# A change to a kernel

A Trainium2 kernel in raw Bass. Each change is traced through the code before it is run; then its result is given, and at the end why.

## The inputs

The reference program's inputs, by name, type and shape:

~~~text
x: float32 [6250, 256]
src: int32 [206250]
dst: int32 [206250]
L0_gnn_W: float32 [256, 256]
L0_gnn_att_src: float32 [4, 64]
L0_gnn_att_dst: float32 [4, 64]
L0_gnn_bias: float32 [256]
L0_ffn_ln_w: float32 [256]
L0_ffn_ln_b: float32 [256]
L0_ffn_W: float32 [256, 256]
L0_ffn_b: float32 [256]
~~~

## The kernel

This version passes the check below. Parts that the changes do not touch are left out, as marked.

~~~python
import itertools
import concourse.bass as bass
from concourse import mybir
from contextlib import ExitStack
F32 = mybir.dt.float32
I32 = mybir.dt.int32
I16 = mybir.dt.int16
U32 = mybir.dt.uint32
U16 = mybir.dt.uint16
BF16 = mybir.dt.bfloat16
ALU = mybir.AluOpType
ACT = mybir.ActivationFunctionType
AX = mybir.AxisListType
N, C, H, HID = 6250, 256, 4, 64
E_IN = 206250
P = 128
NT = -(-N // P)
NODES = P * NT
FULL = N // NT
REST = N - FULL * NT
assert FULL == P - 1
HR = HID + 1
SUMS = H * HR
ROW = SUMS + H
T = 13
STEPS = 124
CW = T * STEPS
EPAD = P * CW
E_LAST = E_IN - (P - 1) * CW
assert 0 < E_LAST <= CW
R = 4
TURNS = STEPS // R
assert TURNS * R == STEPS
L = T + 1
FLY = 6
LATE = STEPS - 5
SB = 403
NSB = EPAD // SB
assert NSB * SB == EPAD and NSB == 4 * P and CW == 4 * SB
NS = NT + 1
BATCH = [0, 2, 5, *range(10, NS + 1, 5)]
assert BATCH[-1] == NS
RL = 14
QT = 7
NQ = NT // QT
assert NQ * QT == NT
NEG = -1.0e30
SLOPE = 0.2
EPS = 1e-5
PAD_DST = 8191
ITERS = 30
CH = 2
NC = -(-NT // CH)
SHORT = NT - (NC - 1) * CH
assert CH == 2 and SHORT == 1
FT = [0, 4, 8, 14, 21, 28, 35, 42, NT]
NF = len(FT) - 1
FRONT = 3
JOIN = FT[FRONT] // CH
assert FT[FRONT] == CH * JOIN
OWN_ACT = [2, 2, 3]
assert all(b - a == QT for a, b in zip(FT[FRONT:], FT[FRONT + 1:]))
HS = 100.0
class Plan:
    def __init__(self, fetch, pace, below, share, norm, own, scale, step, mean, root, ready, every):
        n = QT
        self.at = dict(fetch=(fetch, pace, n), below=(below, 1, 1), share=(share, 1, 1), norm=(norm, 1, 1), own=(own, step, n),
                       scale=(scale, step, n), join=(scale + 1, step, n), both=(scale + 2, step, n),
                       spread=(scale + 3, step, n), mean=(mean, 1, 1), root=(root, 1, 1), ready=(ready, every, n))
    def last(self, stage):
        first, every, count = self.at[stage]
        return first + every * (count - 1)
PLANS = {FRONT: Plan(5, 1, 10, 17, 15, 22, 19, 3, 43, 48, 50, 1)}
for b in range(FRONT + 1, NF):
    q = 24 + 80 * (b - FRONT - 1)
    PLANS[b] = Plan(q, 8, q + 54, q + 62, q + 63, q + 70, q + 70, 11, q + 141, q + 148, q + 151, 3)
def due(q, stage):
    for b, plan in PLANS.items():
        first, every, count = plan.at[stage]
        i = q.n - first
        if 0 <= i < every * count and i % every == 0:
            return b, i // every
# ... lines 83 to 101 stand in the diff
        left[j] -= 1
        last[j] = q
    return made
ORDER = passes()
SEEN = {}
FORMER = []
for q, j in enumerate(ORDER):
    FORMER.append(SEEN.get(j))
    SEEN[j] = q
RT, RX, RV, G3 = 3, 5, 15, 3
assert RV % G3 == 0 and FAR0 % G3 == 0 and ALL % G3 == 0
FAR = [q >= FAR0 and q % 3 != 2 and j != NC - 1 for q, j in enumerate(ORDER)]
def tally(marks):
    return list(itertools.accumulate(int(m) for m in marks))
def ring_tally(marks, ring):
    seen, of = [0] * ring, []
    for q, m in enumerate(marks):
        seen[q % ring] += int(m)
        of.append(seen[q % ring])
    return of
NEARS = tally(not f for f in FAR)
FARS = tally(FAR)
SENT = ring_tally(FAR, RT)
TURNED = ring_tally(FAR, RX)
ROOTS = [q + 1 if q < FAR0 else FAR0 + (q - FAR0) // G3 + 1 for q in range(ALL)]
AHEAD, BEHIND = 3, 2
DONE = {q + BEHIND + 2: j for j, q in SEEN.items()}
FINISHED = {DONE[d]: n + 1 for n, d in enumerate(sorted(DONE))}
SPACED = 3
def stores():
    at, free = {}, 0
    for q, j in sorted((q, j) for j, q in SEEN.items()):
        step = q + BEHIND + 6
        if q < ALL - WIDE:
            step = max(step, free)
            free = step + SPACED
        at[step] = j
    assert len(at) == NC
    return at
STORES = stores()
class At:
    def __init__(self, n):
        self.n = n
        self.runs = 0 <= n < ALL
        if self.runs:
            self.j, self.far = ORDER[n], FAR[n]
            self.w = SHORT if self.j == NC - 1 else CH
            self.u, self.v, self.t, self.x = n % RX, n % RV, n % RT, NEARS[n] % 2
    def on(self, d):
        return At(self.n + d)
class Chain:
    def __init__(self, eng, sem):
        self.eng, self.sem, self.base, self.n, self.reg = eng, sem, 0, 0, 0
    def add(self, ins):
        self.n += 1
        return ins.then_inc(self.sem, 1)
    def mark(self):
        return self.base + self.n
    def wait(self, mark=None):
        self.eng.wait_ge(self.sem, self.reg + (self.mark() if mark is None else mark))
def turns(eng, count, body, chain=None, written=1):
    for i in range(written):
        start = chain.n if chain else 0
        body(i)
    if written == count:
        return
    if chain:
        per = chain.n - start
        chain.base, chain.n = chain.base + chain.n, 0
    with eng.Fori(written, count) as i:
        if chain:
            chain.reg = (i - written) * per
        body(i)
    if chain:
        assert chain.n == per
        chain.base, chain.n, chain.reg = chain.base + per * (count - written), 0, 0
def back(i, u, lag, ring):
    turns_back = (max(lag - u, 0) + ring - 1) // ring
    if isinstance(i, int) and i < turns_back:
        return None
    return i - turns_back, u - lag + turns_back * ring
def schedule(stages, ring):
    def body(i):
        for u in range(ring):
            for stage, lag in stages:
                at = back(i, u, lag, ring)
# ... lines 188 to 190 left out
def drain(stages, ring, steps):
    for extra in range(max(lag for _, lag in stages)):
        for stage, lag in stages:
            if lag > extra:
                k = steps + extra - lag
# ... lines 196 to 963 left out
def scan_ffn(nc, sem, res, dram, out, s_merged):
# ... lines 965 to 967 left out
    with ExitStack() as ctx:
# ... lines 969 to 972 left out
        th, h1, hs = (sb(n, [P, RT, CH * C]) for n in ("th", "h1", "hs"))
        h2, h2T = (sb(n, [P, RX, CH * C]) for n in ("h2", "h2T"))
        turned = nc.dram_tensor("turned", (RX, P, 2 * CH * C), U16).ap()
        apart = sb("apart", [P, 2, 2, QT, H])
# ... lines 977 to 980 left out
        cst = sb("cst", [P, RV, CH, 9])
        cmv = sb("cmv", [P, RV, CH, 2])
        rs = sb("rs", [P, RV, CH])
        nmean = sb("nmean", [P, NT])
        psum = ctx.enter_context(nc.psum_tensor("ps", [P, 8 * 512], F32))
        assert FT[1] * C == 2 * 512 == (FT[2] - FT[1]) * C and (FT[3] - FT[2]) * C == 3 * 512
# ... lines 987 to 1003 left out
        s_added = sem("s_added")
# ... lines 1005 to 1025 left out
        def chunk_rows(ap, j, w):
            return ap[:, j * CH:j * CH + w, :].rearrange("p a c -> p (a c)")
        def iterate(step, after):
            for q in range(ALL + after):
                step(At(q))
        def pieces(b):
            n = FT[b + 1] - FT[b]
            if b == FRONT - 1:
                return [(0, QT - n // 2, 0, n // 2), (1, QT - n // 2, n // 2, n)]
            return [(b % 2, 0, 0, n)]
        def tiles_before(b):
            return QT * (b - FRONT)
        def sync(sp):
            def own_rows(b):
                t0, t1 = FT[b:b + 2]
# ... lines 1041 to 1043 left out
                wait_count(sp, s_turned[q.u], 16 * (TURNED[q.n] - 1))
                sp.dma_start(turned[q.u, :, :], hs[:, q.t, :].bitcast(U16)).then_inc(s_sent[q.t], 16)
            def turn(q):
                sp.wait_ge(s_sent[q.t], 16 * SENT[q.n])
                wait_count(sp, s_prod, q.n + 1 - RX)
                sp.dma_start_transpose(h2T[:, q.u, :].bitcast(U16).rearrange("p (b n) -> p b n", n=2 * P),
                                       turned[q.u, :, :].rearrange("p (l c) -> (p l) c", l=2)).then_inc(s_turned[q.u], 16)
            parts = [0]
            def store(j):
                sp.wait_ge(s_fin, FINISHED[j])
                for p0, p1, t0, t1, rows in node_rows(out, j * CH, min((j + 1) * CH, NT)):
                    sp.dma_start(rows, X[p0:p1, t0:t1, :]).then_inc(s_out, 16)
                    parts[0] += 1
            sp.wait_ge(s_merged, 16)
            for b in range(FRONT + 2):
                if b == 2:
                    sp.wait_ge(s_scaled, 1)
                if b > 2:
                    sp.wait_ge(s_agg, b - 2)
                own_rows(b)
            def own_row(b, i):
                t = FT[b] + i
                sp.wait_ge(s_joined, tiles_before(b - 2) + i + 1)
                sp.dma_start(own[:, b % 2, i, :], haug.rearrange("(p i) c -> p i c", i=NT)[:, t, :]).then_inc(s_own[b], 16)
            loads = {}
            for b in range(FRONT + 2, NF):
                first, every, count = PLANS[b - 2].at["join"]
                for i in range(count):
                    loads[first + every * i + 4] = b, i
            def step(p):
                if p.runs and p.far:
                    send(p)
                q = p.on(-1)
                if q.runs and q.far:
                    turn(q)
                if p.n in loads:
                    own_row(*loads[p.n])
                if p.n in STORES:
                    store(STORES[p.n])
            iterate(step, BEHIND + 7)
            sp.wait_ge(s_out, 16 * parts[0])
        def gpsimd(pool):
            pool.wait_ge(s_merged, 16)
            ch = Chain(pool, s_pffn)
            g = nc.gpsimd
            def end_row(b, i):
                t = FT[b] + i
                wait_count(pool, s_S[t % FLY], 16 * (t // FLY))
                if i == 0 and FRONT <= b < FRONT + 2:
                    pool.wait_ge(s_scaled, FRONT)
                if i == 0 and b >= FRONT + 2:
                    pool.wait_ge(s_weighted, tiles_before(b - 1))
                n, slot, first, _ = next(piece for piece in pieces(b) if piece[2] <= i < piece[3])
                pool.indirect_dma_start(out=S[:, n, slot + i - first, :], out_offset=None, in_=sums[:, :],
                                        in_offset=bass.IndirectOffsetOnAxis(ap=end_idx[:, t:t + 1], axis=0),
                                        ).then_inc(s_S[t % FLY], 16)
            def roots(b):
                t0, t1 = FT[b:b + 2]
                pool.wait_ge(s_x1var, b + 1)
                ch.add(g.tensor_tensor(rstd[:, t0:t1], ve[:, t0:t1], half_neg[:, t0:t1], ALU.pow))
                ch.wait()
                g.tensor_tensor(nmr[:, t0:t1], rstd[:, t0:t1], nmean[:, t0:t1], ALU.mult).then_inc(s_x1root, 1)
            def own_tile(b, i):
                if i == 0:
                    pool.wait_ge(s_own[b], 16 if b < FRONT + 2 else 16 * QT)
                    pool.wait_ge(s_part, b + 1)
                o = own[:, b % 2, i, 0:SUMS].rearrange("p (h f) -> p h f", h=H)[:, :, 0:HID]
                g.tensor_tensor(o, o, part[:, b % 2, 1, i, :].unsqueeze(2).to_broadcast([P, H, HID]), ALU.mult).then_inc(s_ownt, 1)
            def add(q):
                pool.wait_ge(s_tanh, q.n + 1)
                wait_count(pool, s_silu, q.n + 1 - RT)
                pool.nop(nofuse=True)
                n = q.w * C
                g.tensor_tensor(h1[:, q.t, 0:n], chunk_rows(Hs, q.j, q.w), th[:, q.t, 0:n], ALU.add).then_inc(s_add, 1)
            def root(q, count):
                last = q.n + count - 1
                pool.wait_ge(s_ve, last + 1)
                wait_count(pool, s_aff, last + 1 - RV)
                of = slice(q.v, q.v + count)
                g.tensor_tensor(rs[:, of, :], cmv[:, of, :, 1], half_neg[:, 0:count * CH].rearrange("p (a c) -> p a c", c=CH),
# ... lines 1124 to 1132 stand in the diff
            root(At(0), 1)
# ... lines 1134 to 1145 stand in the diff
                if due(p, "root"):
                    roots(due(p, "root")[0])
                if p.runs:
                    add(p)
                if due(p, "own"):
                    own_tile(*due(p, "own"))
                q = p.on(-3)
                if 4 <= q.n < FAR0:
                    root(q, 1)
                if q.n >= FAR0 and q.n % G3 == G3 - 1:
                    root(q.on(1 - G3), G3)
            iterate(step, 3)
        def scalar(act):
            def shares(b):
                act.wait_ge(s_below, b + 1)
                n = FT[b + 1] - FT[b]
                nc.scalar.activation(share[:, b % 2, :, 0:n, :], apart[:, b % 2, :, 0:n, :], ACT.Tanh, scale=0.5).then_inc(s_share, 1)
            def own_tile(b, i):
                if i == 0:
                    act.wait_ge(s_own[b], 16)
                    act.wait_ge(s_part, b + 1)
                for h in range(H):
                    o = own[:, b % 2, i, h * HR:h * HR + HID]
                    last = nc.scalar.activation(o, o, ACT.Copy, scale=part[:, b % 2, 1, i, h:h + 1])
                return last
            def normalise(b, i):
                t = FT[b] + i
                if i == 0:
                    act.wait_ge(s_x1root, b + 1)
                last = nc.scalar.activation(Hs[:, t, :], X[:, t, :], ACT.Identity,
                                            scale=rstd[:, t:t + 1], bias=nmr[:, t:t + 1])
                if t % CH or t == NT - 1:
                    last.then_inc(s_norm, 1)
            def front_own(b):
# ... lines 1180 to 1187 stand in the diff
                act.wait_ge(s_add, q.n + 1)
                wait_count(act, s_ve, q.n + 1 - RX)
                if q.n >= RX:
                    before = q.n - RX
                    if FAR[before]:
                        act.wait_ge(s_split, FARS[before])
                    else:
                        act.wait_ge(s_xp, NEARS[before])
                nc.scalar.activation(h2[:, q.u, 0:n], h1[:, q.t, 0:n], ACT.Silu, scale=1.0 / HS).then_inc(s_silu, 1)
            def copy_t(q):
                n = q.w * C
                act.wait_ge(s_xp, NEARS[q.n])
                wait_count(act, s_prod, q.n + 1 - RX)
                nc.scalar.activation(h2T[:, q.u, 0:n], ps_x[q.x][:, 0:n], ACT.Copy).then_inc(s_h2T, 1)
            def split(q):
                act.wait_ge(s_silu, q.n + 1)
                wait_count(act, s_sent[q.t], 16 * (SENT[q.n] - 1))
                nc.scalar.activation(hs[:, q.t, :].bitcast(U16).rearrange("p (l c) -> p l c", l=2),
                                     h2[:, q.u, :].bitcast(U16).rearrange("p (c l) -> p l c", l=2), ACT.Copy).then_inc(s_split, 1)
            def tanh(q):
                n = q.w * C
                if FORMER[q.n] is None:
                    act.wait_ge(s_norm, q.j + 1)
                else:
                    act.wait_ge(s_aff, FORMER[q.n] + 1)
                wait_count(act, s_add, q.n + 1 - RT)
                act.nop(nofuse=True)
# ... lines 1215 to 1246 stand in the diff
                    tanh(p)
                q = p.on(-2)
# ... lines 1249 to 1258 stand in the diff
            dve.wait_ge(s_merged, 16)
            ch = Chain(dve, s_dffn)
            v = nc.vector
            ch.add(v.memset(cst[:, :, :, 6:8], 0.0))
            ch.add(v.memset(cst[:, :, :, 8:9], C * EPS))
            ch.wait()
            def shares(b):
                t0, t1 = FT[b:b + 2]
                i, n = b % 2, t1 - t0
                for q in range(FLY):
                    dve.wait_ge(s_S[q], 16 * ((t1 - q + FLY - 1) // FLY))
                for m, slot, i0, i1 in pieces(b):
                    gathered, alone = S[:, m, slot:slot + i1 - i0, SUMS:ROW], eself[:, t0 + i0:t0 + i1, :]
                    v.tensor_tensor(apart[:, i, 0, i0:i1, :], gathered, alone, ALU.subtract)
                    last = v.tensor_tensor(apart[:, i, 1, i0:i1, :], alone, gathered, ALU.subtract)
                last.then_inc(s_below, 1)
            def norms(b):
                i, n = b % 2, FT[b + 1] - FT[b]
                d = den[:, i, 0:n, :]
                dve.wait_ge(s_share, b + 1)
                ch.add(v.tensor_scalar(share[:, i, :, 0:n, :], share[:, i, :, 0:n, :], 1.0, None, ALU.add))
                ch.wait()
                for m, slot, i0, i1 in pieces(b):
                    ch.add(v.tensor_tensor(den[:, i, i0:i1, :], S[:, m, slot:slot + i1 - i0, HID:SUMS:HR], share[:, i, 0, i0:i1, :], ALU.mult))
                ch.wait()
                ch.add(v.tensor_tensor(d, d, share[:, i, 1, 0:n, :], ALU.add))
                ch.wait()
                ch.add(v.reciprocal(d, d))
                ch.wait()
                if b >= FRONT:
                    v.tensor_tensor(ps_part[:, i, :, :], share[:, i, 0, :, :], d, ALU.mult)
                    v.tensor_tensor(part[:, i, 1, :, :], share[:, i, 1, :, :], d, ALU.mult).then_inc(s_part, 1)
                    return
                v.tensor_tensor(part[:, i, :, 0:n, :], share[:, i, :, 0:n, :], d.unsqueeze(1).to_broadcast([P, 2, n, H]),
                                ALU.mult).then_inc(s_part, 1)
            def tile_heads(ap, width):
                return ap[:, :, 0:H * width].rearrange("p t (h f) -> p t h f", h=H)[:, :, :, 0:HID]
            def weighted(to, rows, b, a, i0, i1):
                return v.tensor_tensor(tile_heads(to, HID if a == 0 else HR), tile_heads(rows, HR),
                                       part[:, b % 2, a, i0:i1, :].unsqueeze(3).to_broadcast([P, i1 - i0, H, HID]), ALU.mult)
            def gathered(b):
                for m, slot, i0, i1 in pieces(b):
                    last = weighted(Hs[:, FT[b] + i0:FT[b] + i1, :], S[:, m, slot:slot + i1 - i0, :], b, 0, i0, i1)
                return last
            def gathered_tile(b, i):
                return v.tensor_tensor(ps_m.rearrange("p (h f) -> p h f", h=H), S[:, b % 2, i, 0:SUMS].rearrange("p (h f) -> p h f", h=H)[:, :, 0:HID],
                                       ps_part[:, b % 2, i, :].unsqueeze(2).to_broadcast([P, H, HID]), ALU.mult)
            def joined(b, i):
                to = ps_m.rearrange("p (h f) -> p h f", h=H)
                return v.tensor_tensor(to, to, own[:, b % 2, i, 0:SUMS].rearrange("p (h f) -> p h f", h=H)[:, :, 0:HID], ALU.add)
            def own_rows(b, i0, i1):
                o = own[:, b % 2, i0:i1, :]
                return weighted(o, o, b, 1, i0, i1)
            def added(b, i0, i1, agg):
                xs = X[:, FT[b] + i0:FT[b] + i1, :].rearrange("p t c -> p (t c)")
                return v.scalar_tensor_tensor(out=xs, in0=agg, scalar=0.0, in1=xs, op0=ALU.max, op1=ALU.add)
            def tile_joined(b, i):
                for h in range(H):
                    c = slice(h * HR, h * HR + HID)
                    last = v.scalar_tensor_tensor(out=Hs[:, FT[b] + i, h * HID:(h + 1) * HID], in0=S[:, b % 2, i, c],
                                                  scalar=part[:, b % 2, 0, i, h:h + 1], in1=own[:, b % 2, i, c],
                                                  op0=ALU.mult, op1=ALU.add)
                return last
            def spread(b, i):
                return v.bn_stats(bst[:, FT[b] + i, :], X[:, FT[b] + i, :])
            def means(b):
                t0, t1 = FT[b:b + 2]
                for t in range(t0, t1):
                    last = v.bn_aggr(mv[:, t, :], bst[:, t, :])
                ch.add(last)
                ch.wait()
                v.tensor_scalar(nmean[:, t0:t1], mv[:, t0:t1, 0], -1.0, None, ALU.mult)
                v.tensor_scalar(ve[:, t0:t1], mv[:, t0:t1, 1], EPS, 1.0 / (HS * HS), ALU.add, ALU.mult).then_inc(s_x1var, 1)
            def all_joined(b):
                n = FT[b + 1] - FT[b]
                dve.wait_ge(s_part, b + 1)
                dve.wait_ge(s_own[b], 16)
                ch.add(own_rows(b, OWN_ACT[b], n))
                ch.wait()
                for i in range(OWN_ACT[b], n):
# ... lines 1339 to 1343 left out
            def all_added(b):
                n = FT[b + 1] - FT[b]
                if b == 0:
                    dve.wait_ge(s_scaled, 1)
                    agg = Hs[:, FT[b]:FT[b + 1], :].rearrange("p t c -> p (t c)")
# ... lines 1349 to 1351 left out
                added(b, 0, n, agg).then_inc(s_added, 1)
                dve.wait_ge(s_added, b + 1)
                for i in range(n):
                    last = spread(b, i)
                ch.add(last)
                ch.wait()
                means(b)
            def all_weighted(b):
                n = FT[b + 1] - FT[b]
                dve.wait_ge(s_part, b + 1)
                ch.add(gathered(b))
                dve.wait_ge(s_own[b], 16)
                own_rows(b, OWN_ACT[b], n).then_inc(s_scaled, 1)
            at = {}
            def later_part(q):
                if due(q, "below"):
                    shares(due(q, "below")[0])
                if due(q, "norm"):
                    norms(due(q, "norm")[0])
                if due(q, "scale"):
                    b, i = due(q, "scale")
                    if i == 0:
                        dve.wait_ge(s_part, b + 1)
                    gathered_tile(b, i).then_inc(s_weighted, 1)
                if due(q, "join"):
                    b, i = due(q, "join")
                    n = tiles_before(b) + i
                    dve.wait_ge(s_weighted, n + 1)
                    dve.wait_ge(s_ownt, n + 1)
                    joined(b, i).then_inc(s_joined, 1)
                if due(q, "both"):
                    b, i = due(q, "both")
                    n = tiles_before(b) + i
                    dve.wait_ge(s_joined, n + 1)
                    added(b, i, i + 1, ps_m).then_inc(s_taken, 1)
                if due(q, "spread"):
                    b, i = due(q, "spread")
                    dve.wait_ge(s_taken, tiles_before(b) + i + 1)
                    ch.add(spread(b, i))
                    at[b, "spread"] = ch.mark()
                if due(q, "mean"):
                    b = due(q, "mean")[0]
                    ch.wait(at[b, "spread"])
                    means(b)
            def stats(q):
                dve.wait_ge(s_silu, q.n + 1)
                wait_count(dve, s_ve, q.n + 1 - RV)
                for a in range(q.w):
                    last = v.bn_stats(cst[:, q.v, a, 0:6], h2[:, q.u, a * C:(a + 1) * C])
                last.then_inc(s_bn, 1)
            def moments(q):
                dve.wait_ge(s_bn, q.n + 1)
                if q.n >= RV:
                    dve.wait_ge(s_r, ROOTS[q.n - RV])
                dve.nop(nofuse=True)
                for a in range(q.w):
                    last = v.bn_aggr(cmv[:, q.v, a, :], cst[:, q.v, a, :])
                last.then_inc(s_ve, 1)
            def affine(q, a):
                if a == 0:
                    dve.wait_ge(s_prod, q.n + 1)
                    dve.wait_ge(s_r, ROOTS[q.n])
                if a >= q.w:
                    return
                ins = v.scalar_tensor_tensor(out=Hs[:, q.j * CH + a, :], in0=ps_g[q.u][:, a * C:(a + 1) * C],
                                             scalar=rs[:, q.v, a:a + 1], in1=b100[:, :], op0=ALU.mult, op1=ALU.add)
                if a == q.w - 1:
                    ins.then_inc(s_aff, 1)
            def final(j):
                w = SHORT if j == NC - 1 else CH
                dve.wait_ge(s_aff, SEEN[j] + 1)
                v.scalar_tensor_tensor(out=chunk_rows(X, j, w), in0=chunk_rows(Hs, j, w), scalar=1.0 / HS,
                                       in1=chunk_rows(X, j, w), op0=ALU.mult, op1=ALU.add).then_inc(s_fin, 1)
            def spread_of(q):
                stats(q)
                moments(q)
            shares(0)
            norms(0)
            all_joined(0)
            shares(1)
            all_added(0)
            norms(1)
            all_weighted(1)
            shares(2)
# ... lines 1436 to 1452 stand in the diff
                    affine(lag, 0)
                if leads:
                    moments(lead)
                if lags:
                    affine(lag, 1)
                if p.n in DONE:
                    final(DONE[p.n])
            iterate(step, BEHIND + 2)
        def tensor(pe):
            def heads(ap, width):
                return ap[:, 0:H * width].rearrange("p (h f) -> p h f", h=H)[:, :, 0:HID]
            def add_own(b):
                pe.wait_ge(s_scaled, b + 1)
                pe.wait_ge(s_ownw, b + 1)
                for j in range(FT[b + 1] - FT[b]):
                    to = heads(ps_sum[b][:, j * C:(j + 1) * C], HID)
                    nc.tensor.matmul(to, ident[:, :], heads(Hs[:, FT[b] + j, :], HID), start=True, stop=False)
# ... lines 1470 to 1477 stand in the diff
                    last = nc.tensor.transpose(ps_x[q.x][:, n * P:(n + 1) * P], h2[:, q.u, n * P:(n + 1) * P], ident[:, :])
                last.then_inc(s_xp, 1)
            def product(q):
                if q.n in (1, 2):
                    pe.wait_ge(s_added, q.n + 1)
                if q.far:
                    pe.wait_ge(s_turned[q.u], 16 * TURNED[q.n])
                else:
                    pe.wait_ge(s_h2T, NEARS[q.n])
                wait_count(pe, s_aff, q.n + 1 - RX)
                for a in range(q.w):
                    for k in range(2):
                        last = nc.tensor.matmul(ps_g[q.u][:, a * C:(a + 1) * C], h2T[:, q.u, (a * 2 + k) * P:(a * 2 + k + 1) * P],
# ... lines 1491 to 1499 stand in the diff
            transposes(At(3))
# ... lines 1501 to 1509 stand in the diff
            iterate(step, 4)
        return sync, gpsimd, scalar, vector, tensor
def kernel(x, src, dst, L0_gnn_W, L0_gnn_att_src, L0_gnn_att_dst, L0_gnn_bias,
           L0_ffn_ln_w, L0_ffn_ln_b, L0_ffn_W, L0_ffn_b):
    import numpy as np
    import concourse.bacc as bacc
    from concourse.bass_utils import run_bass_kernel_spmd
    arrays = {
        "x": x, "src": src, "dst": dst, "gnn_W": L0_gnn_W, "att_src": L0_gnn_att_src,
        "att_dst": L0_gnn_att_dst, "gnn_bias": L0_gnn_bias, "ln_w": L0_ffn_ln_w, "ln_b": L0_ffn_ln_b,
        "ffn_W": L0_ffn_W, "ffn_b": L0_ffn_b,
    }
    arrays = {n: np.ascontiguousarray(a) for n, a in arrays.items()}
    arrays["src"] = arrays["src"].view(np.uint32)
    nc = bacc.Bacc("TRN2", target_bir_lowering=False, num_devices=1)
    args = [nc.dram_tensor(n, a.shape, mybir.dt.from_np(a.dtype), kind="ExternalInput").ap() for n, a in arrays.items()]
    out = nc.dram_tensor("out", (N, C), F32, kind="ExternalOutput").ap()
    build(nc, *args, out)
    return run_bass_kernel_spmd(nc, [arrays], core_ids=[0]).results[0]["out"]
~~~

## The check

Each version is built for the chip and then run in the instruction-level simulator with its race detector on. The run must end, and the outputs must be finite and agree with the reference within bounds. A version can fail by a data race, a semaphore race, a deadlock, NaN or inf, wrong values, a read of memory that it has not written, or a refusal by the build. The simulator fills memory that was never written with NaN and refuses most reads of bytes that still belong to an earlier tile.

## Change 1, to the kernel above

~~~diff
--- before.py
+++ after.py
@@ -83,19 +83,21 @@
     return None
 def ready_at(j):
     t = min(CH * j + CH, NT) - 1
+    if t < FT[FRONT - 1]:
+        return 0
     if t < FT[FRONT]:
-        return 0
+        return THIRD
     b = (t - FT[FRONT]) // QT + FRONT
     first, every, _ = PLANS[b].at["ready"]
     return first + every * (t - FT[b]) + 1
 ALL = ITERS * NC
 FAR0, EARLY = 54, 60
-APART, WIDE = JOIN, 10
+ROUND, APART, WIDE, THIRD = FT[FRONT - 1] // CH, JOIN, 10, 6
 FAVOUR = 8
 def passes():
     left, last, made = [ITERS] * NC, [-ALL] * NC, []
     for q in range(ALL):
-        apart = APART if q < EARLY else WIDE
+        apart = ROUND if q < THIRD else APART if q < EARLY else WIDE
         free = [j for j in range(NC) if left[j] and ready_at(j) <= q and q - last[j] >= apart]
         j = max(free, key=lambda j: (left[j] - FAVOUR * (j < WIDE), -last[j], -j))
         made.append(j)
@@ -1124,9 +1126,8 @@
                                 ALU.pow).then_inc(s_r, 1)
             for b in range(FRONT):
                 for i in range(FT[b + 1] - FT[b]):
-                    if (b, i) == (2, 5):
-                        roots(0)
                     end_row(b, i)
+            roots(0)
             add(At(0))
             add(At(1))
             roots(1)
@@ -1134,12 +1135,13 @@
             root(At(1), 1)
             add(At(2))
             add(At(3))
+            add(At(4))
             roots(2)
             root(At(2), 1)
             root(At(3), 1)
-            add(At(4))
+            add(At(5))
             def step(p):
-                if p.n < 5:
+                if p.n < 6:
                     return
                 if due(p, "fetch"):
                     end_row(*due(p, "fetch"))
@@ -1180,8 +1182,8 @@
                 for i in range(OWN_ACT[b]):
                     last = own_tile(b, i)
                 last.then_inc(s_ownw, 1)
-            def front_rows(b):
-                for i in range(FT[b + 1] - FT[b]):
+            def front_rows(b, chunk):
+                for i in range(CH * chunk, CH * (chunk + 1)):
                     normalise(b, i)
             def silu(q):
                 n = q.w * C
@@ -1215,32 +1217,38 @@
                 nc.scalar.activation(th[:, q.t, 0:n], chunk_rows(Hs, q.j, q.w), ACT.Tanh, scale=1.0 / HS).then_inc(s_tanh, 1)
             act.wait_ge(s_merged, 16)
             nc.scalar.activation(spare[:, :], half_neg[:, 0:1], ACT.Silu)
-            for b in range(2):
-                shares(b)
-                front_own(b)
-            front_rows(0)
+            shares(0)
+            front_own(0)
+            shares(1)
+            front_own(1)
+            front_rows(0, 0)
             tanh(At(0))
+            shares(2)
+            front_rows(0, 1)
             tanh(At(1))
-            shares(2)
             silu(At(0))
             silu(At(1))
             front_own(2)
-            front_rows(1)
-            tanh(At(2))
-            tanh(At(3))
             copy_t(At(0))
             copy_t(At(1))
+            front_rows(1, 0)
+            tanh(At(2))
+            front_rows(1, 1)
+            tanh(At(3))
+            tanh(At(4))
             silu(At(2))
             silu(At(3))
             copy_t(At(2))
             copy_t(At(3))
-            front_rows(2)
-            tanh(At(4))
+            tanh(At(5))
+            silu(At(4))
             def step(p):
-                if p.n < 5:
+                if p.n <= 5:
                     return
                 if due(p, "share"):
                     shares(due(p, "share")[0])
+                if THIRD <= p.n < THIRD + JOIN - ROUND:
+                    front_rows(FRONT - 1, p.n - THIRD)
                 if due(p, "ready"):
                     normalise(*due(p, "ready"))
                 if p.runs:
@@ -1249,10 +1257,10 @@
                 if q.runs and q.far:
                     split(q)
                 q = p.on(-1)
-                if q.runs:
+                if q.n > 4 and q.runs:
                     silu(q)
                 q = p.on(-3)
-                if 4 <= q.n < ALL and not q.far:
+                if 3 < q.n < ALL and not q.far:
                     copy_t(q)
             iterate(step, 3)
         def vector(dve):
@@ -1436,17 +1444,21 @@
             norms(2)
             all_weighted(2)
             all_added(1)
-            for q in range(2):
-                spread_of(At(q))
+            spread_of(At(0))
+            spread_of(At(1))
             all_added(2)
-            for q in range(2, 4):
-                spread_of(At(q))
+            for a in range(CH):
+                affine(At(0), a)
+            for a in range(CH):
+                affine(At(1), a)
+            spread_of(At(2))
+            spread_of(At(3))
             def step(p):
                 lead = p.on(AHEAD)
                 later_part(p)
-                leads = 4 <= lead.n < ALL
+                leads = 3 < lead.n < ALL
                 lag = p if p.n < FAR0 else p.on(-BEHIND)
-                lags = p.n < FAR0 or FAR0 <= lag.n < ALL
+                lags = 1 < p.n < FAR0 or FAR0 <= lag.n < ALL
                 if leads:
                     stats(lead)
                 if lags:
@@ -1470,8 +1482,6 @@
                     last = nc.tensor.matmul(to, ident[:, :], heads(own[:, b % 2, j, :], HR), start=False, stop=True)
                 last.then_inc(s_agg, 1)
             def transposes(q):
-                if q.n == 0:
-                    pe.wait_ge(s_added, 1)
                 pe.wait_ge(s_silu, q.n + 1)
                 wait_count(pe, s_h2T, NEARS[q.n] - 2)
                 for n in range(q.w * 2):
@@ -1491,9 +1501,9 @@
                                                 WT[:, k, :], start=(k == 0), stop=(k == 1))
                 last.then_inc(s_prod, 1)
             add_own(1)
-            add_own(2)
             transposes(At(0))
             transposes(At(1))
+            add_own(2)
             product(At(0))
             product(At(1))
             transposes(At(2))
@@ -1501,9 +1511,9 @@
             product(At(2))
             product(At(3))
             def step(p):
-                if 4 <= p.n < ALL and not p.far:
+                if 3 < p.n < ALL and not p.far:
                     transposes(p)
-                if 4 + 2 <= p.n < FAR0 + 2:
+                if 3 + 2 < p.n < FAR0 + 2:
                     product(p.on(-2))
                 if p.n >= FAR0 + 4:
                     product(p.on(-4))
~~~

### Trace

1. The diff, hunk by hunk.
 - Order: `ready_at`, `ROUND` = 8//2 = 4, `THIRD` = 6. It changes ORDER, FORMER and the slot-to-chunk map.
 - GpSimd prologue: `roots(0)` goes after all front `end_row`s, `add(At(4))` and `add(At(5))` are in the prologue, and the step guard changes from `p.n < 5` to `p.n < 6`. It touches s_S, s_x1root, s_add, h1.
 - ScalarE: `front_rows(b, chunk)`, with shares, tanh, silu and copies reordered. It touches Hs, th, h2, h2T, s_norm, s_tanh, s_silu, s_h2T.
 - ScalarE step: guard `p.n <= 5`, batch 2 rows normalised at p = 6..8, silu for q.n > 4, copy for q.n > 3.
 - VectorE: `affine` of passes 0 and 1 moved ahead of `spread_of(At(2))`; `lags` starts at 2. It touches s_aff, Hs, ps_g.
 - TensorE: the `s_added` wait is removed from `transposes`, and `add_own(2)` follows `transposes(At(1))`.
 - TensorE step: bounds rewritten.

2. ORDER by hand. For q < 6 chunks 0..3 are free and apart is 4, which gives 0,1,2,3,0,1. At q=6 chunks 4,5,6 become ready and apart is 7: 4,5,6 at q=6..8, then 2 (9-2=7), 3 (10-3=7), 0 (11-4=7), 1 (12-5=7), 4 at 13. After that the cycle has period 7. Is the late order disturbed? At q=51 both orders pick 2. Chunks 0,1,2 then have 22 left and 3..6 have 23, as in the old order. 52..59 give 7,3,8,4,9,5,6,7 in both, and q=60, 61, 62 give 0,1,2 in both. The tail is therefore the old one, and `assert len(at) == NC` and the non-empty `free` are unaffected.

3. Removed wait. Does `transposes(At(0))` still follow s_added 1? It waits s_silu 1, which needs add(0), tanh(0), s_norm 1, s_x1root 1 and s_x1var 1. VectorE increments s_x1var in `means(0)`, after `dve.wait_ge(s_added, b + 1)` with b=0. The chain covers the removed wait. The PSUM layout lines are left out. `product` keeps its s_added waits of 2 and 3 for q.n 1 and 2.

4. Can the prologues block each other?
 - ScalarE `shares(2)` now follows tanh(0). VectorE finishes `all_added(0)` and `shares(2)` before it needs s_share 3, so tanh(0) is not held by it.
 - tanh(4) is chunk 0 with FORMER 0, so it waits s_aff 1. `affine(At(0), 0)` needs s_prod 1 and s_r 1, and follows `all_added(2)`. That needs `add_own(2)`, with s_scaled 3 and s_ownw 3, and `front_own(2)` precedes tanh(4) on ScalarE.
 - product(0) needs s_h2T 1, and both copies precede tanh(4).
 - root(0) and root(1) precede add(2) on GpSimd, so affine(1) has s_r 2.
 - tanh(5) waits s_aff 2 and s_add 3, both available.
 - silu(2) and silu(3) come after tanh(4), and VectorE needs them only after affine(1). No cycle appears.

5. Batch 2 rows. At p=6, 7, 8 `front_rows(2, 0..2)` normalises t=8..13, and s_norm reaches 5, 6, 7. tanh(6), tanh(7), tanh(8) use chunks 4, 5, 6 and wait 5, 6, 7. The counts agree. Normalising t=8 waits s_x1root 3, after VectorE has taken the PSUM sums. The Hs rows that TensorE read in `add_own(2)` are therefore free.

6. VectorE steps. Step 0 does nothing for the FFN, step 1 has stats(4), step 2 has stats(5) and affine(2). stats(5) needs silu(5), issued at ScalarE p=6 after tanh(6), which has no s_aff wait. Generally, from step s = 2 on, stats(s+3) needs tanh(s+4), whose former pass, if it has one, is at least 7 back, hence at most s-3, and already done. This closes.

7. GpSimd step guard. `Plan(5, 1, 10, ...)` for batch 3 has `fetch=(fetch, pace, n)` = (5, 1, 7). `due(q, "fetch")` uses `i = q.n - first`, so the seven fetches fall at p = 5,6,...,11 for i = 0..6. The old guard `if p.n < 5: return` let p=5 reach `end_row(*due(p, "fetch"))`. The new guard is `if p.n < 6: return`, above the fetch. Does anything else issue `end_row(3, 0)`? The prologue loop is `for b in range(FRONT)`, batches 0..2 (t=0..13). It adds only `add(At(5))`, and the plan is not shifted. So the gather for t=14 is never issued.

8. Does that only leave stale data in S, or does a wait catch it? `end_row` increments `s_S[t % FLY]` by 16 with FLY=6. Slot 2 gets t=2 and t=8, that is 32; t=14 is missing. Later fetches:
 - p=6, t=15, slot 3, wait 32: t=3, 9 supply it.
 - p=9, t=18, slot 0, wait 48: t=0, 6, 12 supply it.
 - p=10, t=19, slot 1, wait 48: t=1, 7, 13 supply it.
 - p=11, t=20, slot 2, wait `16 * (20 // 6)` = 48: only 32 has ever been posted.
 The GpSimd queue stops at that wait. It would itself issue the only further increments of s_S[2]. The body of `wait_count` is left out; the passing uses show it as a wait for a positive count.

9. VectorE confirms it independently. `shares(3)`, due at p=10, waits `s_S[2]` for `16 * ((21 - 2 + 5) // 6)` = 64, meaning t=2, 8, 14, 20. That can never arrive. Then no add(11) follows, ScalarE and TensorE run dry, and SP never sees its stores' s_fin.

10. Does an earlier race follow from the skipped `i == 0` branch, `pool.wait_ge(s_scaled, FRONT)`? The fetches of i=1.. write S[:, 1, 1..6], whose earlier readers are batch 1 and 2 weighting on VectorE. GpSimd has passed `roots(2)`, which waits s_x1var 3. VectorE posts that in `means(2)`, after all those readers and their s_scaled, s_agg and s_added chain. They are ordered, so no race comes before the stop.

11. Remaining places: root(2) and root(3) are in the prologue and the step starts root(4) at p=7; copy_t(4) runs at p=7 and product(4) at p=6. None is dropped. The new orders and the removed wait hold. The dropped fetch of t=14 is certain on every schedule and starves waits on GpSimd and VectorE. The forecast is a hang, reached before any output of batch 3 could be wrong.

Verdict before the run: it deadlocks (chance of passing: 3 in 100).

### Result

The version deadlocked.

~~~text
DeadlockException: Deadlock detected!
simulate(): machine quiescent with 7 timeline(s) still parked — deadlock:
  Core 0: PL waits for an instruction of its own.
  Core 0: PL is stuck at I-10593 (RegisterMove, just before kernel.py:1099): s_S2 (Sem211) is 32 and must be >= 48. PL I-10594 (DMACopy, kernel.py:1099) would add 16, but comes 1 instruction after this wait, on the same engine; 4 more instructions would add to it.
  Core 0: PE is stuck at I-41167 (EventSemaphore, just before kernel.py:1488): s_silu (Sem232) is 11 and must be >= 12. ACT I-17025 (Activation, kernel.py:1198) would add 1, but comes 1 instruction after I-17024, where ACT is stuck; 738 more instructions would add to it.
  Core 0: ACT is stuck at I-17024 (EventSemaphore, just before kernel.py:1198): s_add (Sem231) is 11 and must be >= 12. PL I-10598 (TensorTensor, kernel.py:1119) would add 1, but comes 3 instructions after I-10593, where PL is stuck; 738 more instructions would add to it.
  Core 0: SP is stuck at I-574 (DMACopy, kernel.py:1069): s_joined (Sem221) is 0 and must be >= 1. DVE I-30819 (TensorTensor, kernel.py:1316) would add 1, but comes 117 instructions after I-30649, where DVE is stuck; 34 more instructions would add to it.
  Core 0: DVE is stuck at I-30649 (BNStats, kernel.py:1408): s_silu (Sem232) is 11 and must be >= 12. ACT I-17025 (Activation, kernel.py:1198) would add 1, but comes 1 instruction after I-17024, where ACT is stuck; 738 more instructions would add to it.
~~~

## Trying a fix

Steps 7 and 8 found this: `PL` stands at s_S2 32 of 48 because the guard `p.n < 6` skips `end_row(3, 0)`, due at p=5. The repair must issue that gather once, beside the prologue's `add(At(5))`, which replaced pass 5's step.

~~~diff
--- before.py
+++ after.py
@@ -1140,4 +1140,5 @@
             root(At(2), 1)
             root(At(3), 1)
+            end_row(FRONT, 0)
             add(At(5))
             def step(p):
~~~

The gather for t=14 waits for s_S2 at 32 and s_scaled at 3, both reached before `roots(2)` can finish, and raises s_S2 to 48; t=20 then brings 64 for `shares(3)`. No other plan stage falls due at p=5 on GpSimd. The remaining risk is a fault beyond pass 11 in the reordered prologues or the left-out PSUM layout, which the stop could have hidden; the late order is unchanged, so a pass is likely. Chance of passing: 88 in 100.

The patched version passed the check.

The run confirms that tile 14's gather was the missing one, and no second fault appeared; the patched version was not run on a chip. The patch cures the fault: `end_row(FRONT, 0)` runs once, ahead of `add(At(5))`, as step 5 had them. It gives up no part of the change. Setting the guard back to `p.n < 5` and dropping the prologue's `add(At(5))` would issue the same order. The removed `s_added` wait was not tested alone.

## Why change 1 failed

The rule comes from the code: a semaphore wait can be met only by increments that do not themselves stand behind that wait. In the first kernel the guard `p.n < 5` let the first fetch of batch 3 through. A chip would hang too (not run); the Trainium skill's "Debugging Trainium Hangs" names unsatisfiable semaphore waits as a cause.

The trace in hindsight. Steps 7 and 8 decided it, and the message bears them out.

Step 9, "VectorE confirms it independently", is false of this run. DVE is parked in `stats(11)`, at p = 8 since AHEAD is 3, waiting for s_silu 12. It never reaches `shares(3)` at p = 10; its total of 64 is right but not met. Step 11, "starves waits on GpSimd and VectorE", holds for VectorE only through s_silu: GpSimd alone is held by s_S[2].

Step 8 leaned on the left-out body of `wait_count`; the message confirms the wait. Step 3 left the PSUM layout open. The patched version keeps the new orders and the removed `s_added` wait and passes, which settles those doubts for the simulator.

To carry over. When passes move from a stepped loop into a prologue and the loop's early-return guard is raised, list every other stage below that guard and check that whatever falls in the skipped range is now issued in the prologue. Then count its semaphore's increments against the later waits.
